# A change to a kernel

A Trainium2 kernel in raw Bass. Each change is traced through the code before it is run; then its result is given, and at the end why.

## The inputs

From the reference program:

~~~python
kernel_name = 'mk_adj_preln_d4_adj_128_38d3dd'
~~~

The reference program's inputs, by name, type and shape:

~~~text
x: float32 [64, 256, 128]
adj: float32 [256, 256]
L0_gnn_b_lin: float32 [256]
L0_gnn_a: float32 [256]
L1_gnn_Wi: float32 [128, 128]
L1_gnn_bi: float32 [128]
L1_gnn_We: float32 [256, 1]
L1_gnn_be: float32 [1]
L1_gnn_Wn: float32 [256, 128]
L1_gnn_bn: float32 [128]
L1_gnn_Wm: float32 [256, 128]
L1_gnn_bm: float32 [128]
L2_gnn_q: float32 [128, 128]
L2_gnn_k: float32 [128, 128]
L2_gnn_v: float32 [128, 128]
L3_gnn_w3_w: float32 [128, 256]
L3_gnn_w3_b: float32 [128]
L3_gnn_u3_w: float32 [128, 128]
L3_gnn_u3_b: float32 [128]
L3_gnn_w4_w: float32 [128, 256]
L3_gnn_w4_b: float32 [128]
L3_gnn_w5_w: float32 [128, 256]
L3_gnn_w5_b: float32 [128]
L3_gnn_u5_w: float32 [128, 128]
L3_gnn_u5_b: float32 [128]
~~~

## The kernel

This version passes the check below. Parts that the changes do not touch are left out, as marked.

~~~python
from contextlib import ExitStack
import concourse.bass as bass
from concourse import mybir
F32 = mybir.dt.float32
ALU = mybir.AluOpType
ACT = mybir.ActivationFunctionType
AXIS = mybir.AxisListType
P = 128
N = 256
NB = N // P
E = 256
EC = E // P
NEG_SLOPE0 = 0.2
MASK_ALPHA1 = 0.005
LN_EPS = 1e-5
STEPS = 5
LOGIT_BOUND2 = 8.0
GROUPS = 4
ROWS = P // GROUPS
LOTS_B = EC * ROWS
LOTS = 2 * LOTS_B
BLOCKS = GROUPS * NB
RING = 8
ROUNDS = LOTS // RING
LEAD = 4
POST = dict(score=5, exp=6, transpose=10, copy=11, aggregate=12, tanh=14, residual=15)
PRE = dict(stats=40, norm=43, transpose=46, copy=48, project=56, evacuate=61)
LN1 = dict(stats=17, norm=20, transpose=22, copy=24)
L1 = dict(project=26, exp=28, elu=29, edge_terms=31, edge_copy=33, tanh=34, mask=36, aggregate=39, agg_copy=42,
          receive=44, recv_exp=46, recv_elu=47, out=50, residual=53)
LN2 = dict(stats=56, norm=59, transpose=68, copy=70)
L2 = dict(project=73, copy=77, scores=80, tanh=84, exp=86, mask=89, aggregate=94, residual=100)
LN3 = dict(stats=2, norm=5, transpose=8, copy=10)
L3_AT, L3_PERIOD = 12, 22
L3 = dict(message=0, copy=2, gates=4, reset=7, update=8, candidate=10, z_gate=12, tanh=13, state=15, transpose=18, back=20)
SRC_COLS = slice(2 * N - 4, 2 * N)
LOADS_COUNT = 24
DVE_CONST_TURNED, DVE_CONST_ALL = 10, 13
VECTOR_BLOCK, SCALAR_BLOCK = 2.63, 3.57
def stage_costs():
    vector, scalar = [0.0] * LOTS, [0.0] * LOTS
    def put(costs, table, at, **stages):
        for name, cost in stages.items():
            costs[at + table[name]] += cost
    for half in (0, LOTS_B):
        put(vector, POST, half, score=7, transpose=1.5, residual=3.4)
        put(scalar, POST, half, exp=10, copy=4.8, tanh=5)
        put(vector, PRE, half, stats=5.5, evacuate=8.5)
        put(scalar, PRE, half, norm=5, copy=2.6, evacuate=4.8)
    for ln in (LN1, LN2, LN3):
        put(vector, ln, 0, stats=11, norm=10 if ln is not LN3 else 0)
        put(scalar, ln, 0, norm=10 if ln is LN3 else 0, copy=4.8)
    put(vector, L1, 0, elu=10, edge_copy=1.3, mask=12, agg_copy=6, recv_elu=10, residual=6)
    put(scalar, L1, 0, exp=5.7, edge_copy=4.8, tanh=14.2, agg_copy=4.8, recv_exp=5.7)
    put(vector, L2, 0, copy=6, mask=11.4, residual=11.8)
    put(scalar, L2, 0, copy=4.8, tanh=9.6, exp=9.5)
    for s in range(STEPS):
        put(vector, L3, L3_AT + s * L3_PERIOD, update=6, state=18)
        put(scalar, L3, L3_AT + s * L3_PERIOD, copy=4.8, reset=5.7, z_gate=5.7, tanh=5.7, back=4.8 if s < STEPS - 1 else 0)
    return vector, scalar
def share_blocks():
    vector, scalar = stage_costs()
    shares, v, s = [], 0.0, 0.0
    for t in range(LOTS):
        n = min(range(1, BLOCKS), key=lambda n: max(v + (BLOCKS - n) * VECTOR_BLOCK, s + n * SCALAR_BLOCK))
        shares.append(n)
        v += (BLOCKS - n) * VECTOR_BLOCK + vector[t]
        s += n * SCALAR_BLOCK + scalar[t]
    return shares
ACT_BLOCKS = share_blocks()
def gnn_stack(nc, x, adj, L0_b, L0_a, L1_Wi, L1_bi, L1_We, L1_be, L1_Wn, L1_bn, L1_Wm, L1_bm, L2_q, L2_k, L2_v,
              L3_w3_w, L3_w3_b, L3_u3_w, L3_u3_b, L3_w4_w, L3_w4_b, L3_w5_w, L3_w5_b, L3_u5_w, L3_u5_b, out):
    BATCHES = x.shape[0]
    PAIRS = BATCHES // 2
    x_rows = x.rearrange("b (r p) d -> b p r d", p=P)
    out_rows = out.rearrange("b (r p) d -> b p r d", p=P)
    class Turn:
        def __init__(self, m=None, it=None):
            self.m, self.it = m, it
            self.has_main = it is not None or m < PAIRS
            self.has_post = [it is not None or 1 <= m <= PAIRS, self.has_main]
            self.has_l12 = it is not None or 1 <= m <= PAIRS
            self.has_l3 = it is not None or m >= 2
            self.pre_next = it is not None or m < PAIRS - 1
        def at(self, per_turn, more):
            if self.it is None:
                return per_turn * self.m + more
            return self.it * per_turn + (2 * per_turn + more)
    def need(eng, sem, value):
        if isinstance(value, int) and value <= 0:
            return
        eng.wait_ge(sem, value)
    def run_turns(eng, body):
        for m in range(2):
            body(Turn(m=m))
        with eng.Fori(0, PAIRS - 3) as it:
            body(Turn(it=it))
        for m in range(PAIRS - 1, PAIRS + 2):
            body(Turn(m=m))
    with ExitStack() as ctx:
        def sb(name, shape):
            return ctx.enter_context(nc.sbuf_tensor(name, shape, F32))
        def bank(name):
            return ctx.enter_context(nc.psum_tensor(name, [P, 512], F32))
        def sem(name):
            return ctx.enter_context(nc.semaphore(name))
        ident = sb("ident", [P, P])
        ones = sb("ones", [P, P])
        eps = sb("eps", [P, 4])
        minus_one = sb("minus_one", [P, 4])
        minus_half = sb("minus_half", [P, 4])
        A = sb("A", [P, NB, N])
        AT = sb("AT", [P, NB, N])
        a_col = sb("a_col", [P, EC])
        a_lin = sb("a_lin", [P, EC])
        a_lin_wide = sb("a_lin_wide", [P, EC, P])
        a_window = sb("a_window", [P, EC, 2 * ROWS - 1])
        b0_col = sb("b0_col", [P, EC])
        w_lin = sb("w_lin", [P, 3])
        w2_lin_wide = sb("w2_lin_wide", [P, P])
        A_bias = sb("A_bias", [P, NB, N])
        maskT = sb("maskT", [P, NB, N])
        maskT_tmp = sb("maskT_tmp", [P, NB, N])
        Wi = sb("Wi", [P, P])
        We = sb("We", [P, 2])
        be = sb("be", [P, 1])
        We_tgt_wide = sb("We_tgt_wide", [P, P])
        Wn = sb("Wn", [P, 2, P])
        Wm = sb("Wm", [P, 2, P])
        bm_half = sb("bm_half", [1, P])
        cols = sb("cols", [P, 7])
        bias3 = sb("bias3", [P, 3])
        raw2 = sb("raw2", [P, 2, P])
        Wv = sb("Wv", [P, P])
        raw3 = sb("raw3", [P, 3, 2 * P])
        rawu = sb("rawu", [P, 2, P])
        turned = sb("turned", [P, 4, P])
        G = sb("G", [P, P])
        W345 = sb("W345", [P, 3, P])
        qT, kT, u3T, u5T_half = (turned[:, n, :] for n in range(4))
# ... lines 141 to 143 left out
        U = sb("U", [P, 2, EC, N])
        V = sb("V", [P, 2, EC, N])
# ... lines 146 to 165 left out
        OUT = sb("OUT", [P, 4, P])
# ... lines 167 to 185 left out
        YT = sb("YT", [P, 2 * N])
        HV = sb("HV", [P, 4, P + 1])
# ... lines 188 to 196 left out
        cand = sb("cand", [P, 2 * N])
        diff = sb("diff", [P, 2 * N])
        gated = sb("gated", [P, 2 * N])
        S = [bank("S0"), bank("S1")]
        V_bank = [bank("V0"), bank("V1")]
        PA, PB = bank("PA"), bank("PB")
        R0, R1 = bank("R0"), bank("R1")
        loaded = sem("loaded")
        gp_const, dve_const, pe_const = sem("gp_const"), sem("dve_const"), sem("pe_const")
        by_dve = [sem(f"by_dve{n}") for n in range(RING)]
        by_act = [sem(f"by_act{n}") for n in range(RING)]
        freed = [sem(f"freed{n}") for n in range(RING)]
        x_loaded, pre_stats, pre_mv, pre_eps, pre_rstd = (sem(n) for n in "x_loaded pre_stats pre_mv pre_eps pre_rstd".split())
        pre_shift, h0_ready, h0T_psum, h0T_ready = (sem(n) for n in "pre_shift h0_ready h0T_psum h0T_ready".split())
        uv_psum, u_ready, v_ready = (sem(n) for n in "uv_psum u_ready v_ready".split())
        max_ready, exp_bias_ready, prob_ready = (sem(n) for n in "max_ready exp_bias_ready prob_ready".split())
        probT_psum, probT_ready, inv_ready, half_inv_ready = (sem(n) for n in "probT_psum probT_ready inv_ready half_inv_ready".split())
        attn_psum, tanh0_ready, x1_ready = (sem(n) for n in "attn_psum tanh0_ready x1_ready".split())
        ln_stats = [sem(f"ln{n}_stats") for n in (1, 2, 3)]
# ... lines 216 to 228 left out
        exp2_ready, weight2_ready, agg2_psum, inv2_ready, x3_ready = (sem(n) for n in "exp2_ready weight2_ready agg2_psum inv2_ready x3_ready".split())
        x3_held, h3_ready = sem("x3_held"), sem("h3_ready")
        m_psum, mT_ready, r_psum, tr_ready, rh_ready, z_psum, tz_ready = (sem(n) for n in "m_psum mT_ready r_psum tr_ready rh_ready z_psum tz_ready".split())
        cand_psum, cand_ready, diff_ready, gated_ready = (sem(n) for n in "cand_psum cand_ready diff_ready gated_ready".split())
        state_ready, state_psum, state_back = (sem(n) for n in "state_ready state_psum state_back".split())
        out_ready, out_stored = sem("out_ready"), sem("out_stored")
        block = ctx.enter_context(nc.Block())
        @block.sync
        def _(sp):
            def load(dst, src):
                sp.dma_start(dst, src, allow_slow_non_contiguous=True).then_inc(loaded, 16)
                count[0] += 1
            count = [0]
            sp.sem_inc(out_stored, 16)
            sp.dma_start(X0[:, 0], x_rows[0]).then_inc(x_loaded, 16)
            load(A[:], adj.rearrange("(r p) j -> p r j", p=P))
            load(a_col[:], L0_a.rearrange("(c p) -> p c", p=P))
            load(b0_col[:], L0_b.rearrange("(c p) -> p c", p=P))
            load(Wi[:], L1_Wi)
            load(We[:], L1_We.rearrange("(c p) o -> p (c o)", p=P))
            load(be[:], L1_be.partition_broadcast(P))
            load(Wn[:], L1_Wn.rearrange("(c p) o -> p c o", p=P))
            load(Wm[:], L1_Wm.rearrange("(c p) o -> p c o", p=P))
            load(bm_half[:], L1_bm.rearrange("(o d) -> o d", o=1))
            for n, b in enumerate((L1_bi, L1_bn, L3_w3_b, L3_w4_b, L3_w5_b, L3_u3_b, L3_u5_b)):
                load(cols[:, n:n + 1], b.rearrange("(p o) -> p o", o=1))
            load(raw2[:, 0], L2_q)
            load(raw2[:, 1], L2_k)
            load(Wv[:], L2_v)
            for n, w in enumerate((L3_w3_w, L3_w4_w, L3_w5_w)):
                load(raw3[:, n], w)
            load(rawu[:, 0], L3_u3_w)
            load(rawu[:, 1], L3_u5_w)
            assert count[0] == LOADS_COUNT, count
            def body(turn):
                for y in range(2):
                    if turn.has_main and (y == 0 or turn.pre_next):
                        need(sp, x1_ready, turn.at(2, y))
                        b = turn.at(2, y + 1)
                        sp.dma_start(X0[:, 1 - y], x_rows[b] if isinstance(b, int) else x_rows[bass.ds(b, 1)].rearrange("o p r d -> (o p) r d")).then_inc(x_loaded, 16)
                if turn.has_l3:
                    sp.wait_ge(out_ready, turn.at(1, -1))
                    for y in range(2):
                        b = turn.at(2, y - 4)
                        dst = out_rows[b] if isinstance(b, int) else out_rows[bass.ds(b, 1)].rearrange("o p r d -> (o p) r d")
                        sp.dma_start(dst, OUT[:, NB * y:NB * y + NB]).then_inc(out_stored, 16)
                if turn.has_l12:
                    sp.wait_ge(x3_ready, turn.at(1, 0))
                    sp.dma_start(X3_held[:], X3[:]).then_inc(x3_held, 16)
            run_turns(sp, body)
            sp.wait_ge(out_stored, 16 * (BATCHES + 1))
        @block.gpsimd
        def _(gp):
            gp.memset(ident[:], 0.0).then_inc(gp_const, 1)
            gp.wait_ge(gp_const, 1)
            gp.affine_select(out=ident[:], in_=ident[:], compare_op=ALU.not_equal, fill=1.0, base=0,
                             pattern=[[-1, P]], channel_multiplier=1).then_inc(gp_const, 1)
            gp.wait_ge(dve_const, 1)
            def norm_factors(mean, var_, with_shift, rstd_, width, sem_in, sem_eps, sem_rstd, value):
                gp.wait_ge(sem_in, value)
                if with_shift:
                    gp.tensor_tensor(with_shift[0], mean, minus_one[:, 0:width], ALU.mult)
                gp.tensor_tensor(var_[1], var_[0], eps[:, 0:width], ALU.add).then_inc(sem_eps, 1)
                gp.wait_ge(sem_eps, value)
                gp.tensor_tensor(rstd_, var_[1], minus_half[:, 0:width], ALU.pow).then_inc(sem_rstd, 1)
                if with_shift:
                    gp.wait_ge(sem_rstd, value)
                    gp.tensor_tensor(with_shift[1], with_shift[0], rstd_, ALU.mult).then_inc(with_shift[2], 1)
            def pre(value):
                norm_factors(mv0[:, :, 0], (mv0[:, :, 1], var0[:]), (minus_mean0[:], shift0[:], pre_shift), rstd0[:], NB,
                             pre_mv, pre_eps, pre_rstd, value)
            def norm(n, turn):
                norm_factors(mv[:, n, :, 0], (mv[:, n, :, 1], var[:, n]),
                             (minus_mean3[:], shift3[:], ln3_shift) if n == 2 else None, rstd[:, n], 4,
                             ln_mv[n], ln_eps[n], ln_rstd[n], turn.at(1, -(n // 2)))
            pre(1)
            def body(turn):
                for t in range(LOTS):
                    y, p = divmod(t, LOTS_B)
                    if p == PRE["stats"] and turn.has_main and (y == 0 or turn.pre_next):
                        pre(turn.at(2, y + 2))
                    for n, (ln, runs) in enumerate(((LN1, turn.has_l12), (LN2, turn.has_l12), (LN3, turn.has_l3))):
                        if t == ln["stats"] and runs:
                            norm(n, turn)
            run_turns(gp, body)
        @block.vector
        def _(dve):
            chain = [1]
            def constant(ins):
                chain[0] += 1
                ins.then_inc(dve_const, 1)
                dve.wait_ge(dve_const, chain[0])
            dve.memset(eps[:], LN_EPS)
            dve.memset(minus_one[:], -1.0)
            dve.memset(minus_half[:], -0.5).then_inc(dve_const, 1)
            dve.memset(ones[:], 1.0)
            dve.memset(HV[:, :, P:P + 1], 1.0)
            constant(dve.memset(a_window[:], 0.0))
            dve.wait_ge(loaded, 16 * LOADS_COUNT)
            dve.tensor_scalar(a_window[:, :, ROWS - 1:ROWS], a_col[:].unsqueeze(2), 1.0 - NEG_SLOPE0, None, ALU.mult)
            constant(dve.tensor_scalar(a_lin[:], a_col[:], NEG_SLOPE0, None, ALU.mult))
            dve.tensor_copy(We_tgt_wide[:], We[:, 1:2].to_broadcast([P, P]))
            dve.tensor_tensor(bias3[:, 0:2], cols[:, 2:4], cols[:, 5:6].to_broadcast([P, 2]), ALU.add)
            dve.tensor_tensor(bias3[:, 2:3], cols[:, 4:5], cols[:, 6:7], ALU.add)
            dve.tensor_scalar(bm_half[:], bm_half[:], 0.5, None, ALU.add)
            constant(dve.tensor_copy(a_lin_wide[:], a_lin[:].unsqueeze(2).to_broadcast([P, EC, P])))
            constant(dve.tensor_scalar(bias3[:, 0:2], bias3[:, 0:2], 0.5, None, ALU.mult))
            dve.wait_ge(pe_const, 1)
            constant(dve.tensor_copy(AT[:], R0[:].rearrange("p (r i) -> p r i", r=NB)))
            constant(dve.tensor_scalar(maskT_tmp[:], AT[:], 0.0, -0.5 * MASK_ALPHA1, ALU.not_equal, ALU.mult))
            constant(dve.tensor_scalar(maskT_tmp[:], maskT_tmp[:], 0.5 * MASK_ALPHA1, None, ALU.add))
            constant(dve.scalar_tensor_tensor(maskT[:], AT[:], 0.5, maskT_tmp[:], ALU.mult, ALU.add))
            dve.wait_ge(pe_const, 2)
            dve.tensor_copy(turned[:, 0:3], R1[:, 0:3 * P].rearrange("p (n k) -> p n k", n=3))
            dve.tensor_scalar(turned[:, 3], R1[:, 3 * P:4 * P], 0.5, None, ALU.mult)
            constant(dve.tensor_copy(W345[:], PB[:, 0:3 * P].rearrange("p (n k) -> p n k", n=3)))
            at_const_ready = chain[0]
            constant(dve.tensor_tensor(W345[:, 0], W345[:, 0], W345[:, 1], ALU.subtract))
            dve.wait_ge(pe_const, 3)
            dve.tensor_copy(G[:], R0[:, 0:P])
            constant(dve.tensor_copy(w_lin[:], R1[:, 0:3]))
            dve.tensor_copy(w2_lin_wide[:], w_lin[:, 1:2].to_broadcast([P, P]))
            constant(dve.tensor_scalar(A_bias[:], A[:], w_lin[:, 2:3], None, ALU.add))
            assert (at_const_ready, chain[0]) == (DVE_CONST_TURNED, DVE_CONST_ALL), (at_const_ready, chain[0])
            def blocks(turn, t):
                y, p = divmod(t, LOTS_B)
                row, c = divmod(p, EC)
                place, rnd = t % RING, t // RING
                need(dve, freed[place], turn.at(ROUNDS, rnd))
                if p == 0:
                    dve.wait_ge(u_ready, turn.at(2, y + 1))
                    dve.wait_ge(v_ready, turn.at(2, y + 1))
                for n in range(BLOCKS - ACT_BLOCKS[t]):
                    g, half = divmod(n, NB)
                    i = half * P + g * ROWS + row
                    last = dve.tensor_scalar(ring[:, place, g, half * N:(half + 1) * N], V[:, y, c],
                                             U[:, y, c, i:i + 1], 0.0, ALU.add, ALU.max)
                last.then_inc(by_dve[place], 1)
            def pre(p, y, value):
                if p == PRE["stats"]:
                    dve.wait_ge(x_loaded, value * 16)
                    for r in range(NB):
                        last = dve.bn_stats(st0[:, r], X0[:, y, r])
                    last.then_inc(pre_stats, 1)
                    dve.wait_ge(pre_stats, value)
                    dve.memset(wait_carrier[:], 0.0)
                    for r in range(NB):
                        last = dve.bn_aggr(mv0[:, r], st0[:, r])
                    last.then_inc(pre_mv, 1)
                if p == PRE["evacuate"]:
                    dve.wait_ge(uv_psum, value)
                    dve.tensor_copy(lin_i[:, y], PA[:, N:N + NB])
                    for c in range(EC):
                        last = dve.tensor_scalar(U[:, y, c], PB[:, c * N:(c + 1) * N], b0_col[:, c:c + 1], None, ALU.add)
                    last.then_inc(u_ready, 1)
            def post(p, y, value, lots_done):
                if p == POST["score"]:
                    dve.wait_ge(freed[RING - 1], lots_done)
                    dve.tensor_reduce(neg_max[:], S[y][:].rearrange("p (r j) -> p r j", r=NB), AXIS.X, ALU.max,
                                      negate=True).then_inc(max_ready, 1)
                    dve.wait_ge(max_ready, value)
                    for r in range(NB):
                        last = dve.scalar_tensor_tensor(exp_bias[:, r:r + 1], neg_max[:, r:r + 1], lin_i[:, y, r:r + 1],
                                                        lin_i[:, y, r:r + 1], ALU.subtract, ALU.add)
                    last.then_inc(exp_bias_ready, 1)
                if p == POST["transpose"]:
                    dve.wait_ge(prob_ready, value)
                    dve.reciprocal(inv_sum[:], row_sum[:]).then_inc(inv_ready, 1)
                    dve.wait_ge(inv_ready, value)
                    dve.tensor_scalar(half_inv[:], inv_sum[:], 0.5, None, ALU.mult).then_inc(half_inv_ready, 1)
                if p == POST["residual"]:
                    dve.wait_ge(tanh0_ready, value)
                    dve.scalar_tensor_tensor(X1[:, NB * y:NB * y + NB], tanh0[:], 0.5, X0[:, y], ALU.mult,
                                             ALU.add).then_inc(x1_ready, 1)
            def norm(t, ln, n, src, pair):
                if t == ln["stats"]:
                    for r in range(4):
# ... lines 406 to 412 left out
                if t == ln["norm"] and n < 2:
# ... lines 414 to 417 left out
                    last.then_inc(ln_normed[n], 1)
            def elu(bank_, bias, exp_, dst, sem_exp, sem_min, sem_out, turn):
                dve.wait_ge(sem_exp, turn.at(1, 0))
                dve.tensor_scalar(exp_[:], exp_[:], 1.0, 1.0, ALU.min, ALU.subtract).then_inc(sem_min, 1)
                dve.wait_ge(sem_min, turn.at(1, 0))
                dve.scalar_tensor_tensor(dst[:], bank_[:], bias, exp_[:], ALU.add, ALU.max).then_inc(sem_out, 1)
            def layer1(t, turn):
                pair = turn.at(1, 0)
# ... lines 426 to 430 left out
                if t == L1["edge_copy"]:
                    dve.wait_ge(edge_psum, pair)
                    dve.tensor_scalar(src_bias[:], PA[:, SRC_COLS], be[:], 0.5, ALU.add, ALU.mult).then_inc(src_ready, 1)
                if t == L1["mask"]:
                    dve.wait_ge(edge_tanh, pair)
# ... lines 436 to 438 left out
                if t == L1["agg_copy"]:
                    dve.wait_ge(agg1_psum, pair)
                    dve.tensor_tensor(selfT[:], xhT[:], S[1][:], ALU.mult).then_inc(selfT_ready, 1)
                if t == L1["recv_elu"]:
                    elu(V_bank[1], cols[:, 1:2], exp1r, recvT, recv_exp, recv_min, recvT_ready, turn)
                if t == L1["residual"]:
                    dve.wait_ge(out1_psum, pair)
                    dve.tensor_tensor(X2[:], S[1][:].rearrange("p (r d) -> p r d", r=4), X1[:],
                                      ALU.add).then_inc(x2_ready, 1)
            def layer2(t, turn):
                pair = turn.at(1, 0)
# ... lines 450 to 452 left out
                if t == L2["copy"]:
                    dve.wait_ge(y_psum, pair)
                    dve.tensor_copy(HV[:, :, 0:P], V_bank[0][:].rearrange("p (r d) -> p r d", r=4)).then_inc(hv_ready, 1)
                if t == L2["mask"]:
                    dve.wait_ge(exp2_ready, pair)
                    dve.tensor_tensor(weight2[:], weight2[:], AT[:].unsqueeze(1).to_broadcast([P, 2, NB, N]),
                                      ALU.mult).then_inc(weight2_ready, 1)
                if t == L2["residual"]:
                    dve.wait_ge(agg2_psum, pair)
# ... lines 462 to 471 left out
            def layer3(t, turn):
# ... lines 473 to 480 left out
                if p == L3["update"]:
                    dve.wait_ge(tr_ready, step)
                    dve.scalar_tensor_tensor(rh[:], tr[:], 1.0, h3T[:], ALU.add, ALU.mult).then_inc(rh_ready, 1)
                if p == L3["state"]:
                    dve.wait_ge(cand_ready, step)
                    dve.tensor_tensor(diff[:], cand[:], h3T[:], ALU.subtract).then_inc(diff_ready, 1)
                    dve.wait_ge(diff_ready, step)
                    dve.wait_ge(tz_ready, step)
                    dve.scalar_tensor_tensor(gated[:], tz[:], 1.0, diff[:], ALU.add, ALU.mult).then_inc(gated_ready, 1)
                    dve.wait_ge(gated_ready, step)
                    dve.scalar_tensor_tensor(h3T[:], gated[:], 0.5, h3T[:], ALU.mult, ALU.add).then_inc(state_ready, 1)
                if p == L3["back"] and s == STEPS - 1:
                    dve.wait_ge(state_psum, step)
                    dve.wait_ge(out_stored, turn.at(32, -48))
                    dve.tensor_tensor(OUT[:], R1[:].rearrange("p (r d) -> p r d", r=4), X3_held[:], ALU.add).then_inc(out_ready, 1)
            for p in sorted(PRE.values()):
                pre(p, 0, 1)
            def body(turn):
                for t in range(LOTS):
                    y, p = divmod(t, LOTS_B)
                    if turn.has_main:
                        blocks(turn, t)
                    if turn.has_post[y]:
                        post(p, 1 - y, turn.at(2, y), turn.at(ROUNDS, y * ROUNDS // 2))
                    if turn.has_main and (y == 0 or turn.pre_next):
                        pre(p, 1 - y, turn.at(2, y + 2))
                    if turn.has_l12:
                        layer1(t, turn)
                        layer2(t, turn)
                    if turn.has_l3:
                        layer3(t, turn)
            run_turns(dve, body)
        @block.scalar
        def _(act):
            def blocks(turn, t):
                y, p = divmod(t, LOTS_B)
                row, c = divmod(p, EC)
                place, rnd = t % RING, t // RING
                need(act, freed[place], turn.at(ROUNDS, rnd))
                if p == 0:
                    act.wait_ge(u_ready, turn.at(2, y + 1))
                for n in range(BLOCKS - ACT_BLOCKS[t], BLOCKS):
                    g, half = divmod(n, NB)
                    i = half * P + g * ROWS + row
                    last = act.activation(ring[:, place, g, half * N:(half + 1) * N], V_bank[y][:, c * N:(c + 1) * N], ACT.Relu,
                                          bias=U[:, y, c, i:i + 1])
                last.then_inc(by_act[place], 1)
            def pre(p, y, value):
                if p == PRE["norm"]:
                    act.wait_ge(pre_shift, value)
                    for r in range(NB):
                        last = act.activation(H0[:, y, r], X0[:, y, r], ACT.Relu, bias=shift0[:, r:r + 1], scale=rstd0[:, r:r + 1])
                    last.then_inc(h0_ready, 1)
                if p == PRE["copy"]:
                    act.wait_ge(h0T_psum, value)
                    act.activation(H0T[:, y], PA[:, 0:N], ACT.Copy).then_inc(h0T_ready, 1)
                if p == PRE["evacuate"]:
                    act.wait_ge(uv_psum, value)
                    act.activation(V[:, y], V_bank[y][:].rearrange("p (c n) -> p c n", c=EC), ACT.Copy).then_inc(v_ready, 1)
            def post(p, y, value):
                if p == POST["exp"]:
                    act.wait_ge(exp_bias_ready, value)
                    for r in range(NB):
                        last = act.activation(prob[:, r], S[y][:, r * N:(r + 1) * N], ACT.Exp, bias=exp_bias[:, r:r + 1],
                                              accum_out=row_sum[:, r:r + 1])
                    last.then_inc(prob_ready, 1)
                if p == POST["copy"]:
                    act.wait_ge(probT_psum, value)
                    act.activation(probT[:], PB[:].rearrange("p (r i) -> p r i", r=NB), ACT.Copy).then_inc(probT_ready, 1)
                if p == POST["tanh"]:
                    act.wait_ge(attn_psum, value)
                    act.wait_ge(half_inv_ready, value)
                    for r in range(NB):
                        last = act.activation(tanh0[:, r], PA[:, r * P:(r + 1) * P], ACT.Tanh, scale=half_inv[:, r:r + 1])
                    last.then_inc(tanh0_ready, 1)
            def layer1(t, turn):
# ... lines 557 to 560 left out
                if t == L1["exp"]:
                    act.wait_ge(xh_psum, pair)
                    act.activation(exp1[:], V_bank[1][:], ACT.Exp, bias=cols[:, 0:1]).then_inc(xh_exp, 1)
                if t == L1["edge_copy"]:
                    act.wait_ge(edge_psum, pair)
# ... lines 566 to 577 left out
                if t == L1["recv_exp"]:
                    act.wait_ge(recv_psum, pair)
                    act.activation(exp1r[:], V_bank[1][:], ACT.Exp, bias=cols[:, 1:2]).then_inc(recv_exp, 1)
            def layer2(t, turn):
                pair = turn.at(1, 0)
# ... lines 583 to 597 left out
            def layer3(t, turn):
# ... lines 599 to 604 left out
                if t == LN3["copy"]:
                    act.wait_ge(hT_psum[2], pair)
                    act.activation(h3T[:], R0[:], ACT.Copy).then_inc(hT_ready[2], 1)
                s, p = divmod(t - L3_AT, L3_PERIOD)
                if not 0 <= s < STEPS:
                    return
                step = turn.at(STEPS, s + 1 - 2 * STEPS)
                if p == L3["copy"]:
                    act.wait_ge(m_psum, step)
                    act.activation(mT[:], R0[:], ACT.Copy).then_inc(mT_ready, 1)
                if p == L3["reset"]:
                    act.wait_ge(r_psum, step)
                    act.activation(tr[:], R1[:], ACT.Tanh, bias=bias3[:, 1:2], scale=0.5).then_inc(tr_ready, 1)
                if p == L3["z_gate"]:
                    act.wait_ge(z_psum, step)
                    act.activation(tz[:], R1[:], ACT.Tanh, bias=bias3[:, 0:1], scale=0.5).then_inc(tz_ready, 1)
                if p == L3["tanh"]:
                    act.wait_ge(cand_psum, step)
                    act.activation(cand[:], R0[:], ACT.Tanh, bias=bias3[:, 2:3]).then_inc(cand_ready, 1)
                if p == L3["back"] and s < STEPS - 1:
                    act.wait_ge(state_psum, step)
                    act.activation(h3[:], R1[:].rearrange("p (r d) -> p r d", r=4), ACT.Copy).then_inc(state_back, 1)
            act.wait_ge(dve_const, DVE_CONST_ALL)
            for p in sorted(PRE.values()):
                pre(p, 0, 1)
            def body(turn):
                for t in range(LOTS):
                    y, p = divmod(t, LOTS_B)
                    if turn.has_main:
                        blocks(turn, t)
                    if turn.has_post[y]:
                        post(p, 1 - y, turn.at(2, y))
                    if turn.has_main and (y == 0 or turn.pre_next):
                        pre(p, 1 - y, turn.at(2, y + 2))
                    if turn.has_l12:
                        layer1(t, turn)
                        layer2(t, turn)
                    if turn.has_l3:
                        layer3(t, turn)
            run_turns(act, body)
        @block.tensor
        def _(pe):
            def mm(dst, lhsT, rhs, start=True, stop=True):
                return pe.matmul(dst, lhsT, rhs, start=start, stop=stop)
            pe.wait_ge(gp_const, 2)
            pe.wait_ge(loaded, 16 * LOADS_COUNT)
            for j in range(NB):
                for i in range(NB):
                    last = pe.transpose(R0[:, j * N + i * P:j * N + (i + 1) * P], A[:, i, j * P:(j + 1) * P], ident[:])
            last.then_inc(pe_const, 1)
            for n, w in enumerate((raw2[:, 0], raw2[:, 1], rawu[:, 0], rawu[:, 1])):
                pe.transpose(R1[:, n * P:(n + 1) * P], w, ident[:])
            for n in range(3):
                for half in range(2):
                    last = mm(PB[:, n * P:(n + 1) * P], raw3[:, n, half * P:(half + 1) * P], ident[:], half == 0, half == 1)
            last.then_inc(pe_const, 1)
            pe.wait_ge(dve_const, DVE_CONST_TURNED)
            mm(R0[:, 0:P], qT, kT)
            for j in range(2):
                for c in range(EC):
                    mm(R1[:, j:j + 1], A[:, c, j * P:(j + 1) * P], a_lin[:, c:c + 1], c == 0, c == EC - 1)
            for c in range(EC):
                last = mm(R1[:, 2:3], a_lin_wide[:, c], b0_col[:, c:c + 1], c == 0, c == EC - 1)
            last.then_inc(pe_const, 1)
            pe.wait_ge(dve_const, DVE_CONST_ALL)
            def lot(turn, t):
                y, p = divmod(t, LOTS_B)
                row, c = divmod(p, EC)
                place, rnd = t % RING, t // RING
                if p == 0:
                    need(pe, prob_ready, turn.at(2, y - 1))
                    if y == 0:
                        need(pe, x3_ready, turn.at(1, -1))
                    elif turn.has_l12:
                        pe.wait_ge(x2_ready, turn.at(1, 0))
                    pe.wait_ge(h0T_ready, turn.at(2, y + 1))
                    pe.matmul(S[y][:].rearrange("p (r j) -> p r j", r=NB), w2_lin_wide[:],
                              H0T[:, y].unsqueeze(1).to_broadcast([P, NB, N]), start=True, stop=False,
                              skip_group_check=True)
                    pe.matmul(S[y][:].rearrange("p (r j) -> p r j", r=NB), ident[:], A_bias[:], start=False, stop=False,
                              skip_group_check=True)
                pe.wait_ge(by_dve[place], turn.at(ROUNDS, rnd + 1))
                pe.wait_ge(by_act[place], turn.at(ROUNDS, rnd + 1))
                for g in range(GROUPS):
                    last = pe.matmul(S[y][g * ROWS:(g + 1) * ROWS, :], a_window[:, c, ROWS - 1 - row:2 * ROWS - 1 - row],
                                     ring[:, place, g], start=False, stop=p == LOTS_B - 1, skip_group_check=True)
                last.then_inc(freed[place], 1)
            def pre(p, y, value, bank_read=None):
                if p == PRE["transpose"]:
                    pe.wait_ge(h0_ready, value)
                    for r in range(NB):
                        last = pe.transpose(PA[:, r * P:(r + 1) * P], H0[:, y, r], ident[:])
                    last.then_inc(h0T_psum, 1)
                if p == PRE["project"]:
                    pe.wait_ge(h0T_ready, value)
                    if bank_read is not None:
                        pe.wait_ge(*bank_read)
                    for r in range(NB):
                        mm(PA[:, N + r:N + r + 1], H0T[:, y, r * P:(r + 1) * P], w_lin[:, 0:1])
                    for j, bank_ in enumerate((PB, V_bank[y])):
                        for c in range(EC):
                            last = mm(bank_[:, c * N:(c + 1) * N], AT[:, j, c * P:(c + 1) * P], H0T[:, y])
                    last.then_inc(uv_psum, 1)
            def post(p, y, value):
                if p == POST["transpose"]:
                    pe.wait_ge(prob_ready, value)
                    for j in range(NB):
                        for i in range(NB):
                            last = pe.transpose(PB[:, j * N + i * P:j * N + (i + 1) * P], prob[:, i, j * P:(j + 1) * P], ident[:])
                    last.then_inc(probT_psum, 1)
                if p == POST["aggregate"]:
                    pe.wait_ge(probT_ready, value)
                    for i in range(NB):
                        for j in range(NB):
                            last = mm(PA[:, i * P:(i + 1) * P], probT[:, j, i * P:(i + 1) * P], H0[:, y, j], j == 0, j == NB - 1)
                    last.then_inc(attn_psum, 1)
            def turn_blocks(n, bank_):
                for r in range(4):
                    last = pe.transpose(bank_[:, r * P:(r + 1) * P], h3[:, r] if n == 2 else normed[:, n, r], ident[:])
                last.then_inc(hT_psum[n], 1)
            def layer1(t, turn):
# ... lines 726 to 729 left out
                if t == L1["project"]:
                    pe.wait_ge(hT_ready[0], pair)
                    mm(V_bank[1][:], Wi[:], h1T[:]).then_inc(xh_psum, 1)
                if t == L1["edge_terms"]:
                    pe.wait_ge(xhT_ready, pair)
# ... lines 735 to 750 left out
                if t == L1["receive"]:
                    pe.wait_ge(aggT_ready, pair)
                    mm(V_bank[1][:], Wn[:, 0], aggT[:], True, False)
                    pe.wait_ge(selfT_ready, pair)
                    mm(V_bank[1][:], Wn[:, 1], selfT[:], False, True).then_inc(recv_psum, 1)
                if t == L1["out"]:
                    pe.wait_ge(recvT_ready, pair)
# ... lines 758 to 790 left out
            def layer3(t, turn):
# ... lines 792 to 808 left out
                if p == L3["gates"]:
                    pe.wait_ge(mT_ready, step)
                    mm(R1[:], W345[:, 1], mT[:], True, False)
                    mm(R1[:], u3T, h3T[:], False, True).then_inc(r_psum, 1)
                    mm(R0[:], W345[:, 2], mT[:], True, False)
                if p == L3["candidate"]:
                    pe.wait_ge(tr_ready, step)
                    pe.matmul(R1[:], W345[:, 0], mT[:], start=False, stop=True, skip_group_check=True).then_inc(z_psum, 1)
                    pe.wait_ge(rh_ready, step)
                    mm(R0[:], u5T_half, rh[:], False, True).then_inc(cand_psum, 1)
                if p == L3["transpose"]:
                    pe.wait_ge(state_ready, step)
                    pe.wait_ge(tz_ready, step)
                    for n in range(4):
                        last = pe.transpose(R1[:, n * P:(n + 1) * P], h3T[:, n * P:(n + 1) * P], ident[:])
                    last.then_inc(state_psum, 1)
            for p in sorted(PRE.values()):
                pre(p, 0, 1)
            def body(turn):
                for t in range(LOTS):
                    if turn.has_main:
                        lot(turn, t)
                    t += LEAD
                    if t >= LOTS:
                        continue
                    y, p = divmod(t, LOTS_B)
                    if turn.has_post[y]:
                        post(p, 1 - y, turn.at(2, y))
                    if turn.has_main and (y == 0 or turn.pre_next):
                        pre(p, 1 - y, turn.at(2, y + 2), (x3_ready if y else recvT_ready, turn.at(1, 0)) if turn.has_l12 else None)
                    if turn.has_l12:
                        layer1(t, turn)
                        layer2(t, turn)
                    if turn.has_l3:
                        layer3(t, turn)
            run_turns(pe, body)
_INS = ["x", "adj", "L0_gnn_b_lin", "L0_gnn_a", "L1_gnn_Wi", "L1_gnn_bi", "L1_gnn_We", "L1_gnn_be", "L1_gnn_Wn",
# ... lines 846 to 848 left out
def kernel(**inputs):
# ... lines 850 to 854 left out
    for name in _INS:
        a = np.ascontiguousarray(inputs[name])
        arrays[f"in_{name}"] = a
        args.append(nc.dram_tensor(f"in_{name}", a.shape, mybir.dt.from_np(a.dtype), kind="ExternalInput").ap())
    out = nc.dram_tensor("out", inputs["x"].shape, F32, kind="ExternalOutput").ap()
# ... lines 860 to 863 left out
~~~

## The check

Each version is built for the chip and then run in the instruction-level simulator with its race detector on. The run must end, and the outputs must be finite and agree with the reference within bounds. A version can fail by a data race, a semaphore race, a deadlock, NaN or inf, wrong values, a read of memory that it has not written, or a refusal by the build. The simulator fills memory that was never written with NaN and refuses most reads of bytes that still belong to an earlier tile.

## Change 1, to the kernel above

~~~diff
--- before.py
+++ after.py
@@ -34,8 +34,10 @@
 L3_AT, L3_PERIOD = 12, 22
 L3 = dict(message=0, copy=2, gates=4, reset=7, update=8, candidate=10, z_gate=12, tanh=13, state=15, transpose=18, back=20)
 SRC_COLS = slice(2 * N - 4, 2 * N)
-LOADS_COUNT = 24
-DVE_CONST_TURNED, DVE_CONST_ALL = 10, 13
+LOADS0, LOADS_REST = 3, 21
+SETUP_REST = dict(vector_raw=12, transpose=14, vector_turned=20, product=24, vector_product=30, ready=34)
+DVE_CONST_A_LIN, DVE_CONST_ALL = 4, 7
+DVE_REST_TURNED, DVE_REST_ALL = 6, 7
 VECTOR_BLOCK, SCALAR_BLOCK = 2.63, 3.57
 def stage_costs():
     vector, scalar = [0.0] * LOTS, [0.0] * LOTS
@@ -203,6 +205,7 @@
         R0, R1 = bank("R0"), bank("R1")
         loaded = sem("loaded")
         gp_const, dve_const, pe_const = sem("gp_const"), sem("dve_const"), sem("pe_const")
+        loaded_rest, dve_rest_const, pe_rest_const = sem("loaded_rest"), sem("dve_rest_const"), sem("pe_rest_const")
         by_dve = [sem(f"by_dve{n}") for n in range(RING)]
         by_act = [sem(f"by_act{n}") for n in range(RING)]
         freed = [sem(f"freed{n}") for n in range(RING)]
@@ -235,15 +238,13 @@
         block = ctx.enter_context(nc.Block())
         @block.sync
         def _(sp):
-            def load(dst, src):
-                sp.dma_start(dst, src, allow_slow_non_contiguous=True).then_inc(loaded, 16)
-                count[0] += 1
-            count = [0]
+            def load(dst, src, done=loaded_rest):
+                sp.dma_start(dst, src, allow_slow_non_contiguous=True).then_inc(done, 16)
             sp.sem_inc(out_stored, 16)
             sp.dma_start(X0[:, 0], x_rows[0]).then_inc(x_loaded, 16)
-            load(A[:], adj.rearrange("(r p) j -> p r j", p=P))
-            load(a_col[:], L0_a.rearrange("(c p) -> p c", p=P))
-            load(b0_col[:], L0_b.rearrange("(c p) -> p c", p=P))
+            load(A[:], adj.rearrange("(r p) j -> p r j", p=P), loaded)
+            load(a_col[:], L0_a.rearrange("(c p) -> p c", p=P), loaded)
+            load(b0_col[:], L0_b.rearrange("(c p) -> p c", p=P), loaded)
             load(Wi[:], L1_Wi)
             load(We[:], L1_We.rearrange("(c p) o -> p (c o)", p=P))
             load(be[:], L1_be.partition_broadcast(P))
@@ -259,7 +260,6 @@
                 load(raw3[:, n], w)
             load(rawu[:, 0], L3_u3_w)
             load(rawu[:, 1], L3_u5_w)
-            assert count[0] == LOADS_COUNT, count
             def body(turn):
                 for y in range(2):
                     if turn.has_main and (y == 0 or turn.pre_next):
@@ -313,43 +313,43 @@
             run_turns(gp, body)
         @block.vector
         def _(dve):
-            chain = [1]
-            def constant(ins):
-                chain[0] += 1
-                ins.then_inc(dve_const, 1)
-                dve.wait_ge(dve_const, chain[0])
-            dve.memset(eps[:], LN_EPS)
-            dve.memset(minus_one[:], -1.0)
-            dve.memset(minus_half[:], -0.5).then_inc(dve_const, 1)
-            dve.memset(ones[:], 1.0)
-            dve.memset(HV[:, :, P:P + 1], 1.0)
-            constant(dve.memset(a_window[:], 0.0))
-            dve.wait_ge(loaded, 16 * LOADS_COUNT)
-            dve.tensor_scalar(a_window[:, :, ROWS - 1:ROWS], a_col[:].unsqueeze(2), 1.0 - NEG_SLOPE0, None, ALU.mult)
-            constant(dve.tensor_scalar(a_lin[:], a_col[:], NEG_SLOPE0, None, ALU.mult))
-            dve.tensor_copy(We_tgt_wide[:], We[:, 1:2].to_broadcast([P, P]))
-            dve.tensor_tensor(bias3[:, 0:2], cols[:, 2:4], cols[:, 5:6].to_broadcast([P, 2]), ALU.add)
-            dve.tensor_tensor(bias3[:, 2:3], cols[:, 4:5], cols[:, 6:7], ALU.add)
-            dve.tensor_scalar(bm_half[:], bm_half[:], 0.5, None, ALU.add)
-            constant(dve.tensor_copy(a_lin_wide[:], a_lin[:].unsqueeze(2).to_broadcast([P, EC, P])))
-            constant(dve.tensor_scalar(bias3[:, 0:2], bias3[:, 0:2], 0.5, None, ALU.mult))
-            dve.wait_ge(pe_const, 1)
-            constant(dve.tensor_copy(AT[:], R0[:].rearrange("p (r i) -> p r i", r=NB)))
-            constant(dve.tensor_scalar(maskT_tmp[:], AT[:], 0.0, -0.5 * MASK_ALPHA1, ALU.not_equal, ALU.mult))
-            constant(dve.tensor_scalar(maskT_tmp[:], maskT_tmp[:], 0.5 * MASK_ALPHA1, None, ALU.add))
-            constant(dve.scalar_tensor_tensor(maskT[:], AT[:], 0.5, maskT_tmp[:], ALU.mult, ALU.add))
-            dve.wait_ge(pe_const, 2)
-            dve.tensor_copy(turned[:, 0:3], R1[:, 0:3 * P].rearrange("p (n k) -> p n k", n=3))
-            dve.tensor_scalar(turned[:, 3], R1[:, 3 * P:4 * P], 0.5, None, ALU.mult)
-            constant(dve.tensor_copy(W345[:], PB[:, 0:3 * P].rearrange("p (n k) -> p n k", n=3)))
-            at_const_ready = chain[0]
-            constant(dve.tensor_tensor(W345[:, 0], W345[:, 0], W345[:, 1], ALU.subtract))
-            dve.wait_ge(pe_const, 3)
-            dve.tensor_copy(G[:], R0[:, 0:P])
-            constant(dve.tensor_copy(w_lin[:], R1[:, 0:3]))
-            dve.tensor_copy(w2_lin_wide[:], w_lin[:, 1:2].to_broadcast([P, P]))
-            constant(dve.tensor_scalar(A_bias[:], A[:], w_lin[:, 2:3], None, ALU.add))
-            assert (at_const_ready, chain[0]) == (DVE_CONST_TURNED, DVE_CONST_ALL), (at_const_ready, chain[0])
+            def constant(ins, step, done=dve_const):
+                ins.then_inc(done, 1)
+                dve.wait_ge(done, step)
+            def setup_layer0():
+                constant(dve.memset(a_window[:], 0.0), 2)
+                dve.wait_ge(loaded, 16 * LOADS0)
+                dve.tensor_scalar(a_window[:, :, ROWS - 1:ROWS], a_col[:].unsqueeze(2), 1.0 - NEG_SLOPE0, None, ALU.mult)
+                constant(dve.tensor_scalar(a_lin[:], a_col[:], NEG_SLOPE0, None, ALU.mult), 3)
+                constant(dve.tensor_copy(a_lin_wide[:], a_lin[:].unsqueeze(2).to_broadcast([P, EC, P])), DVE_CONST_A_LIN)
+                dve.wait_ge(pe_const, 1)
+                constant(dve.tensor_copy(AT[:], R0[:].rearrange("p (r i) -> p r i", r=NB)), 5)
+                dve.wait_ge(pe_const, 2)
+                constant(dve.tensor_copy(w_lin[:], R1[:, 0:3]), 6)
+                dve.tensor_copy(w2_lin_wide[:], w_lin[:, 1:2].to_broadcast([P, P]))
+                constant(dve.tensor_scalar(A_bias[:], A[:], w_lin[:, 2:3], None, ALU.add), DVE_CONST_ALL)
+            def setup_rest(t):
+                if t == SETUP_REST["vector_raw"]:
+                    dve.wait_ge(loaded_rest, 16 * LOADS_REST)
+                    dve.memset(ones[:], 1.0)
+                    dve.memset(HV[:, :, P:P + 1], 1.0)
+                    dve.tensor_copy(We_tgt_wide[:], We[:, 1:2].to_broadcast([P, P]))
+                    dve.tensor_scalar(bm_half[:], bm_half[:], 0.5, None, ALU.add)
+                    dve.tensor_tensor(bias3[:, 0:2], cols[:, 2:4], cols[:, 5:6].to_broadcast([P, 2]), ALU.add)
+                    constant(dve.tensor_tensor(bias3[:, 2:3], cols[:, 4:5], cols[:, 6:7], ALU.add), 1, dve_rest_const)
+                    constant(dve.tensor_scalar(bias3[:, 0:2], bias3[:, 0:2], 0.5, None, ALU.mult), 2, dve_rest_const)
+                    constant(dve.tensor_scalar(maskT_tmp[:], AT[:], 0.0, -0.5 * MASK_ALPHA1, ALU.not_equal, ALU.mult), 3, dve_rest_const)
+                    constant(dve.tensor_scalar(maskT_tmp[:], maskT_tmp[:], 0.5 * MASK_ALPHA1, None, ALU.add), 4, dve_rest_const)
+                    dve.scalar_tensor_tensor(maskT[:], AT[:], 0.5, maskT_tmp[:], ALU.mult, ALU.add)
+                if t == SETUP_REST["vector_turned"]:
+                    dve.wait_ge(pe_rest_const, 1)
+                    dve.tensor_copy(turned[:, 0:3], R1[:, 0:3 * P].rearrange("p (n k) -> p n k", n=3))
+                    dve.tensor_scalar(turned[:, 3], R1[:, 3 * P:4 * P], 0.5, None, ALU.mult)
+                    constant(dve.tensor_copy(W345[:], R0[:, 0:3 * P].rearrange("p (n k) -> p n k", n=3)), 5, dve_rest_const)
+                    constant(dve.tensor_tensor(W345[:, 0], W345[:, 0], W345[:, 1], ALU.subtract), DVE_REST_TURNED, dve_rest_const)
+                if t == SETUP_REST["vector_product"]:
+                    dve.wait_ge(pe_rest_const, 2)
+                    constant(dve.tensor_copy(G[:], R0[:, 0:P]), DVE_REST_ALL, dve_rest_const)
             def blocks(turn, t):
                 y, p = divmod(t, LOTS_B)
                 row, c = divmod(p, EC)
@@ -493,13 +493,19 @@
                     dve.wait_ge(state_psum, step)
                     dve.wait_ge(out_stored, turn.at(32, -48))
                     dve.tensor_tensor(OUT[:], R1[:].rearrange("p (r d) -> p r d", r=4), X3_held[:], ALU.add).then_inc(out_ready, 1)
-            for p in sorted(PRE.values()):
-                pre(p, 0, 1)
+            dve.memset(eps[:], LN_EPS)
+            dve.memset(minus_one[:], -1.0)
+            dve.memset(minus_half[:], -0.5).then_inc(dve_const, 1)
+            pre(PRE["stats"], 0, 1)
+            setup_layer0()
+            pre(PRE["evacuate"], 0, 1)
             def body(turn):
                 for t in range(LOTS):
                     y, p = divmod(t, LOTS_B)
                     if turn.has_main:
                         blocks(turn, t)
+                    if turn.m == 0:
+                        setup_rest(t)
                     if turn.has_post[y]:
                         post(p, 1 - y, turn.at(2, y), turn.at(ROUNDS, y * ROUNDS // 2))
                     if turn.has_main and (y == 0 or turn.pre_next):
@@ -624,7 +630,6 @@
                 if p == L3["back"] and s < STEPS - 1:
                     act.wait_ge(state_psum, step)
                     act.activation(h3[:], R1[:].rearrange("p (r d) -> p r d", r=4), ACT.Copy).then_inc(state_back, 1)
-            act.wait_ge(dve_const, DVE_CONST_ALL)
             for p in sorted(PRE.values()):
                 pre(p, 0, 1)
             def body(turn):
@@ -632,6 +637,9 @@
                     y, p = divmod(t, LOTS_B)
                     if turn.has_main:
                         blocks(turn, t)
+                    if turn.m == 0 and t == SETUP_REST["ready"]:
+                        act.wait_ge(loaded_rest, 16 * LOADS_REST)
+                        act.wait_ge(dve_rest_const, DVE_REST_ALL)
                     if turn.has_post[y]:
                         post(p, 1 - y, turn.at(2, y))
                     if turn.has_main and (y == 0 or turn.pre_next):
@@ -646,27 +654,34 @@
         def _(pe):
             def mm(dst, lhsT, rhs, start=True, stop=True):
                 return pe.matmul(dst, lhsT, rhs, start=start, stop=stop)
-            pe.wait_ge(gp_const, 2)
-            pe.wait_ge(loaded, 16 * LOADS_COUNT)
-            for j in range(NB):
-                for i in range(NB):
-                    last = pe.transpose(R0[:, j * N + i * P:j * N + (i + 1) * P], A[:, i, j * P:(j + 1) * P], ident[:])
-            last.then_inc(pe_const, 1)
-            for n, w in enumerate((raw2[:, 0], raw2[:, 1], rawu[:, 0], rawu[:, 1])):
-                pe.transpose(R1[:, n * P:(n + 1) * P], w, ident[:])
-            for n in range(3):
-                for half in range(2):
-                    last = mm(PB[:, n * P:(n + 1) * P], raw3[:, n, half * P:(half + 1) * P], ident[:], half == 0, half == 1)
-            last.then_inc(pe_const, 1)
-            pe.wait_ge(dve_const, DVE_CONST_TURNED)
-            mm(R0[:, 0:P], qT, kT)
-            for j in range(2):
+            def setup_layer0():
+                pe.wait_ge(gp_const, 2)
+                pe.wait_ge(loaded, 16 * LOADS0)
+                for j in range(NB):
+                    for i in range(NB):
+                        last = pe.transpose(R0[:, j * N + i * P:j * N + (i + 1) * P], A[:, i, j * P:(j + 1) * P], ident[:])
+                last.then_inc(pe_const, 1)
+                pe.wait_ge(dve_const, DVE_CONST_A_LIN)
+                for j in range(2):
+                    for c in range(EC):
+                        mm(R1[:, j:j + 1], A[:, c, j * P:(j + 1) * P], a_lin[:, c:c + 1], c == 0, c == EC - 1)
                 for c in range(EC):
-                    mm(R1[:, j:j + 1], A[:, c, j * P:(j + 1) * P], a_lin[:, c:c + 1], c == 0, c == EC - 1)
-            for c in range(EC):
-                last = mm(R1[:, 2:3], a_lin_wide[:, c], b0_col[:, c:c + 1], c == 0, c == EC - 1)
-            last.then_inc(pe_const, 1)
-            pe.wait_ge(dve_const, DVE_CONST_ALL)
+                    last = mm(R1[:, 2:3], a_lin_wide[:, c], b0_col[:, c:c + 1], c == 0, c == EC - 1)
+                last.then_inc(pe_const, 1)
+            def setup_rest(t):
+                if t == SETUP_REST["transpose"]:
+                    pe.wait_ge(loaded_rest, 16 * LOADS_REST)
+                    for n, w in enumerate((raw2[:, 0], raw2[:, 1], rawu[:, 0], rawu[:, 1])):
+                        pe.transpose(R1[:, n * P:(n + 1) * P], w, ident[:])
+                    for n in range(3):
+                        for half in range(2):
+                            last = mm(R0[:, n * P:(n + 1) * P], raw3[:, n, half * P:(half + 1) * P], ident[:], half == 0, half == 1)
+                    last.then_inc(pe_rest_const, 1)
+                if t == SETUP_REST["product"]:
+                    pe.wait_ge(dve_rest_const, DVE_REST_TURNED)
+                    mm(R0[:, 0:P], qT, kT).then_inc(pe_rest_const, 1)
+                if t == SETUP_REST["ready"]:
+                    pe.wait_ge(dve_rest_const, DVE_REST_ALL)
             def lot(turn, t):
                 y, p = divmod(t, LOTS_B)
                 row, c = divmod(p, EC)
@@ -822,8 +837,10 @@
                     for n in range(4):
                         last = pe.transpose(R1[:, n * P:(n + 1) * P], h3T[:, n * P:(n + 1) * P], ident[:])
                     last.then_inc(state_psum, 1)
-            for p in sorted(PRE.values()):
-                pre(p, 0, 1)
+            setup_layer0()
+            pre(PRE["transpose"], 0, 1)
+            pe.wait_ge(dve_const, DVE_CONST_ALL)
+            pre(PRE["project"], 0, 1)
             def body(turn):
                 for t in range(LOTS):
                     if turn.has_main:
@@ -832,6 +849,8 @@
                     if t >= LOTS:
                         continue
                     y, p = divmod(t, LOTS_B)
+                    if turn.m == 0:
+                        setup_rest(t)
                     if turn.has_post[y]:
                         post(p, 1 - y, turn.at(2, y))
                     if turn.has_main and (y == 0 or turn.pre_next):
~~~

### Trace

1. The hunks, in the diff's order.
 - Constants: 24 loads become 3 plus 21; setup places 12, 14, 20, 24, 30, 34; `dve_const` ends at 7, `dve_rest_const` at 7.
 - Three new semaphores.
 - Sync: `A`, `a_col`, `b0_col` count on `loaded`; the others on `loaded_rest`.
 - Vector: constants split into `setup_layer0` and `setup_rest(t)`; W345 is read from R0, not PB.
 - Vector start: three memsets, stats, setup, evacuate; then `setup_rest` after `blocks` in turn 0.
 - Scalar: the `dve_const` wait is removed; two waits enter at t = 34.
 - Tensor: the same split; R0 and R1 are written during turn 0; the start order changes.

2. Load counts. On `loaded`: 3 × 16 = 48 = 16 * LOADS0. On `loaded_rest`: Wi, We, be, Wn, Wm, bm_half (6), cols (7), raw2 (2), Wv (1), raw3 (3), rawu (2) = 21, so 336. Every wait asks for the full total of its semaphore, so no subset of DMAs can satisfy it.

3. `dve_const` values. The `minus_half` memset gives 1, a_window 2, a_lin 3, a_lin_wide 4, AT 5, w_lin 6, A_bias 7. The arguments of `constant` are 2, 3, `DVE_CONST_A_LIN` = 4, 5, 6, 7. `dve_rest_const`: bias3[2:3] 1, the bias3 scaling 2, maskT_tmp 3 and 4, W345 5, the subtraction 6, G 7. Both sequences agree, and only VectorE increments either one.

4. Does a Vector instruction read a fresh result of its own engine without a wait? The Trainium skill's VectorE page says the drain does not make that safe. The a_window overwrite follows wait 2; a_lin_wide follows 3; w2_lin_wide and A_bias follow 6. The bias3[:, 0:2] write comes two instructions before the increment to 1, and ScalarE/VectorE queues are strict FIFO, so wait 1 stands between it and its reader. maskT_tmp is waited at 3 and 4. W345[:, 0] is read after wait 5. maskT itself carries no increment, but increments 5 to 7 follow it and are waited before its reader in turn 1.

5. Is the initial chain live? VectorE waits `x_loaded` 16, raises `pre_mv`, then begins setup. GpSimd needs `dve_const` 1, raised before the stats, and produces `pre_shift`. ScalarE makes H0. TensorE waits `gp_const` 2 and `loaded` 48, transposes A into R0, raises `pe_const` 1, waits `dve_const` 4 (which needs only the loads), fills R1[:, 0:3] and raises `pe_const` 2. It then transposes H0 into PA, waits 7 and projects. VectorE reaches 7 using only `pe_const` 2. Evacuate waits `uv_psum` last. There is no cycle.

6. What did the deleted ScalarE wait on `dve_const` cover? `pre` norm reads X0, shift0 and rstd0 after `pre_shift`; that follows the X0 stats and hence the load. The copy waits `h0T_psum`; evacuate waits `uv_psum`, issued after TensorE's wait for 7. `blocks` reads U after `u_ready`. The weight operands printed for ScalarE, `cols` and `bias3`, are first used in turn 1 or later, past the t = 34 waits on 336 and 7. Nothing printed loses its order.

7. PSUM during the start. VectorE reads R0 for AT while TensorE may write R1 or PA: different banks. VectorE reads R1 for w_lin after `pe_const` 2, while TensorE writes only PA. ScalarE reads PA[:, 0:N]; TensorE writes PA[:, N:N+2] only after `h0T_ready`. PB now has no setup use before projection.

8. Are R0 and R1 free in turn 0? ROWS = 32, LOTS_B = 64, LOTS = 128. Turn 0 has `has_l12` and `has_l3` false, so only lots (S), pre (PA, PB, V) and the second half's post (S, PA, PB) run there. TensorE writes R1 and R0 after lot 10 (t = 14), having already waited `dve_const` 7, past both old readers. VectorE at t = 20 waits `pe_rest_const` 1 and reads R1[:, 0:512] and R0[:, 0:384], all written. The product into R0[:, 0:128] waits 6, after those reads. G is read after `pe_rest_const` 2.

9. Accumulation bits in R0: each n runs start on half 0, add on half 1, then the next n starts. The skill's PSUM page says a start clears bits for the bank but not data, so finished groups survive. R1's columns 0, 1 and 2 are likewise sequential groups.

10. Can the turn-0 insertions lock the ring of 8? `blocks(t)` needs lot t−8.
 - VectorE after blocks 20 waits for TensorE's work after lot 10.
 - TensorE after lot 20 waits for VectorE's work after blocks 20, which needs lot 12.
 - VectorE after blocks 30, needing lot 22, waits for the product after lot 20.
 - TensorE after lot 30 waits for 7, raised after blocks 30.
 - ScalarE after blocks 34 needs lot 26 and then 7.
 Each wait points to earlier work.

11. Who fills the moved data before a first read? b0_col in evacuate follows VectorE's wait for 48. TensorE's lots use a_window, w2_lin_wide and A_bias after 7. Weights used from turn 1 follow TensorE's 336 wait, and ones, HV's last column, G, W345, u3T and u5T_half follow its wait for 7 (qT and kT its wait for 6). `be` on VectorE follows its 336 wait at t = 12. Readers in the left-out parts of layer1 and layer2 run only from turn 1.

12. `x_loaded`: could the second X0 DMA help meet `wait_ge(x_loaded, 16)`? `turn.at(2, 0)` is 0, so the sync queue issues it with no wait, and the skill's DMA page warns about two transfers sharing a semaphore. The old kernel's VectorE wait on the 24 loads did not order X0[:, 0] either. The diff leaves both DMAs, their queue and 24 loads between them; it only lets VectorE wait earlier, before the second is likely issued. This exposure is unchanged in structure and a small residual risk.

13. Second-trip reuse of mv0 and st0: VectorE rewrites them at t = 40, after its initial evacuate waited `uv_psum`, which follows H0, `pre_shift` and the GpSimd reads. Closed. For iterated turns `turn.m` is None, so `turn.m == 0` emits setup exactly once.

14. The riskiest new access is W345's passage through R0 amid the ring. `dve.wait_ge(pe_rest_const, 1)` closes it on one side and `pe.wait_ge(dve_rest_const, DVE_REST_TURNED)` on the other. With no fault found in the printed lines, a pass is expected.

Verdict before the run: it passes the check (chance of passing: 87 in 100).

### Result

The version failed with a semaphore race.

~~~text
SemaphoreRace: SP (I-78) increments semaphore 131:x_loaded from 16 to 32 and is not ordered after DVE (I-296)'s wait for it >= 16, which can be met by SP (I-53) (incremented it to 16) and also by this update: on hardware the wait may pass after either.
~~~

## Trying a fix

Step 12 found this overlap but let it stand: SP (I-53) fills `X0[:, 0]`, and SP (I-78) takes 131:x_loaded from 16 to 32 unordered after DVE (I-296)'s wait for 16. `sp.wait_ge(pre_stats, 1)` supplies that order.

~~~diff
--- before.py
+++ after.py
@@ -276,4 +276,5 @@
                     sp.wait_ge(x3_ready, turn.at(1, 0))
                     sp.dma_start(X3_held[:], X3[:]).then_inc(x3_held, 16)
+            sp.wait_ge(pre_stats, 1)
             run_turns(sp, body)
             sp.wait_ge(out_stored, 16 * (BATCHES + 1))
~~~

`pre_stats` reaches 1 only after VectorE has passed its wait for 16, so the second X0 transfer now follows that wait. All setup loads are issued first, and the statistics need only the first X0 transfer, so no cycle arises. Later X0 transfers wait on `x1_ready`: the one to 48 needs a residual that follows the wait for 32. What remains is a fault in the moved setup, possibly through left-out lines, that this race hid. Chance of passing: 88 in 100.

The patched version passed the check.

The run confirms that the race is gone and that no other fault shows in the check; the patched version was not run on a chip. The patch cures the fault. It gives up the overlap of the second X0 transfer with the first and its statistics, slightly more than needed: `sp.wait_ge(x_loaded, 16)` at the same place should also do, untried. Later X0 transfers are already held by `x1_ready`.

## Why change 1 failed

Unless the waiter already knows that the increments it counted have landed, another DMA's increment that its wait did not count is safe only when ordered after the wait or after those increments. The Trainium skill's DMA page adds that an increment lands after every earlier write from its SDMA engine. Before the change, the stats followed the full `loaded` count, and `A` uses all 16 engines behind `X0[:, 0]`, so the first increments had landed. That the checker credits this is likely, not shown.

A chip could be harmed: by the same page, mixed engine increments of two DMAs in flight can fill the count while data is missing. With 24 loads between, this may be rare.

The trace in hindsight. Step 12 found the place and closed it wrongly. "The old kernel's VectorE wait on the 24 loads did not order X0[:, 0] either" was assumed; the full count did imply that the first transfer had landed. "This exposure is unchanged in structure" ignored that the diff moves the wait ahead of that count. The likelihood of late issue was used as an order, though `need` emits nothing at 0. Step 1 listed the moved stats without the wait that they lost.

Step 4 miscounts: the `bias3[:, 0:2]` write is one instruction before the increment to 1, not two; its conclusion stands.

To carry over. When a change moves a wait on a DMA semaphore ahead of another wait, check that every later increment of that semaphore is ordered after the moved wait or after the increments that it counts; a distance in the queue is no order.
